# A change to a kernel

A Trainium2 kernel in raw Bass. Each change is traced through the code before it is run; then its result is given, and at the end why.

## The inputs

From the reference program:

~~~python
kernel_name = 'mk_vit_tower_cls_d1_tok_img1024_r4_82cc04'
~~~

The reference program's inputs, by name, type and shape:

~~~text
x: float32 [8, 1, 512, 256]
cls_tok: float32 [1, 1, 256]
L0_tok_w_qkv: float32 [768, 256]
L0_tok_b_qkv: float32 [768]
L0_tok_w_out: float32 [256, 256]
L0_tok_b_out: float32 [256]
L0_attn_a_params: float32 [128]
L0_attn_B_w: float32 [256, 256]
L0_attn_C_w: float32 [256, 256]
L0_attn_D: float32 [256]
L0_ffn_Wg_s: float32 [512, 256]
L0_ffn_Wu_s: float32 [512, 256]
L0_ffn_Wd_s: float32 [256, 512]
L0_ffn_Wg: float32 [8, 512, 256]
L0_ffn_Wu: float32 [8, 512, 256]
L0_ffn_Wd: float32 [8, 256, 512]
L0_ffn_Wr: float32 [8, 256]
L0_ffn_rb: float32 [8]
~~~

## The kernel

This version passes the check below. Parts that the changes do not touch are left out, as marked.

~~~python
from contextlib import ExitStack
import numpy as np
import concourse.bass as bass
from concourse import mybir
FP32 = mybir.dt.float32
BF16 = mybir.dt.bfloat16
I32 = mybir.dt.int32
U32 = mybir.dt.uint32
ALU = mybir.AluOpType
ACT = mybir.ActivationFunctionType
AX = mybir.AxisListType
P = 128
B, S, D = 8, 512, 256
DC = D // P
TT = S // P
H, HD = 16, 16
G = 4
NG = H // G
PARTS = 3
Q_PART = (0, 0, 0, 1, 1, 2)
K_PART = (0, 1, 2, 0, 1, 0)
KROWS = HD * len(Q_PART)
SROWS = KROWS + PARTS
VW = 2 * HD
E = 8
F = 512
FC = F // P
T1 = S + 1
ROWS = B * T1
CAP = (ROWS + P - 1) // P
RING = 8
TILES = -(-((2 * ROWS + E * (P - 1)) // P) // RING) * RING
SPARE = TILES - 2 * ROWS // P
SLOTS = (E * CAP + SPARE) * P
EPS = 1e-5
def short(ap):
    return ap.bitcast(mybir.dt.float32r)
def split_products(pe, out, lhs, rhs, start, stop):
    for n, (a, b) in enumerate(((0, 0), (0, 1), (1, 0))):
        mm = pe.matmul(out, short(lhs[a]), short(rhs[b]), start=(start and n == 0), stop=(stop and n == 2))
    return mm
def places(nc, ctx):
    def sb(name, shape, dtype):
        return ctx.enter_context(nc.sbuf_tensor(name, shape, dtype))
    def pb(name, shape, dtype):
        return ctx.enter_context(nc.psum_tensor(name, shape, dtype))
    def sem(name):
        return ctx.enter_context(nc.semaphore(name))
    return sb, pb, sem
def chain(eng, sem, start):
    count = [0]
    def link(instruction, wait=True):
        count[0] += 1
        instruction.then_inc(sem, 1)
        if wait:
            eng.wait_ge(sem, start + count[0])
    return link
def stage_qkv(nc, mem, dram):
    wqkv, bqk, bv = mem["wqkv"], mem["bqk"], mem["bv"]
    with ExitStack() as ctx:
        sb, pb, sem = places(nc, ctx)
        xt = mem["wu_e"][:, 0:2, :, :]
        qk_full, qk_rest = (mem["wu_e"][:, n:n + 2, :, :].rearrange("p e c n -> p (e c) n") for n in (2, 4))
        qk_parts = sb("qk_parts", [P, 4, PARTS, S], BF16)
        v_ones = sb("v_ones", [P, TT, H, VW], FP32)
        qk_ps = pb("qk_ps", [P, 4, S], FP32)
        v_ps = pb("v_ps", [P, 2, 2, D], FP32)
        fold_ps = pb("fold_ps", [P, 2, S], FP32)
        b_w, c_T = mem["mix_ud"][:, 0:2, :], mem["mix_ud"][:, 2:4, :]
        to_planes, from_planes = mem["mix_u"][:, 0:2, :], mem["mix_u"][:, 2:4, :]
        a_col = sb("a_col", [P, 1], FP32)
        sine = sb("sine", [P, P], FP32)
        before_f = sb("before_f", [P, P], FP32)
        lam = sb("lam", [P, 4], FP32)
        weights_in = sem("weights_in")
        x_in = [sem(f"x_in{n}") for n in range(2)]
        x_used = [sem(f"x_used{n}") for n in range(2)]
        qk_out = [sem(f"qk_out{n}") for n in range(4)]
        cut = [sem(f"cut{n}") for n in range(4)]
        parts_stored = [sem(f"parts_stored{n}") for n in range(4)]
        qk_made = sem("qk_made")
        v_half_made = sem("v_half_made")
        cut_step = sem("cut_step")
        v_step = sem("v_step")
        v_stored = sem("v_stored")
        ones_set = sem("ones_set")
        later_in = sem("later_in")
        omega_made = sem("omega_made")
        folded = sem("folded")
        lam_step = sem("lam_step")
        filled = sem("filled")
        block = ctx.enter_context(nc.Block())
        later_loads = mem["later_loads"] + [
            (a_col[:, :], dram["a_params"]), (sine[:, :], dram["sine"]), (b_w[:, :, :], dram["b_w"]),
            (c_T[:, :, :], dram["c_T"]), (to_planes[:, :, :], dram["to_planes"]),
            (from_planes[:, :, :], dram["from_planes"]), (before_f[:, :], dram["before"])]
        @block.gpsimd
        def _(pool):
            pool.memset(v_ones[:, :, :, :], 1.0).then_inc(ones_set, 1)
            with pool.Fori(0, B // 2) as i:
                for par in range(2):
                    pool.wait_ge(x_used[par], i)
                    pool.wait_ge(ones_set, 1)
                    pool.dma_start(xt[:, par, :, :], dram["xT"][bass.ds(2 * i + par, 1), :, :, :]
                                   .rearrange("b c p t -> p (b c) t")).then_inc(x_in[par], 16)
            pool.memset(mem["max_parts"][:, :, :], 0.0).then_inc(ones_set, 1)
            pool.wait_ge(ones_set, 2)
            pool.memset(mem["k_rows"][KROWS:SROWS, :, :, :], 1.0)
        @block.sync
        def _(sp):
            for dst, src in mem["first_loads"]:
                sp.dma_start(dst, src).then_inc(weights_in, 16)
            for dst, src in later_loads:
                sp.dma_start(dst, src).then_inc(later_in, 16)
            sp.dma_start(dram["table"][0:SLOTS, :].rearrange("(p n) c -> p (n c)", p=P),
                         dram["table_init"].rearrange("(p n) c -> p (n c)", p=P)).then_inc(filled, 16)
            sp.wait_ge(lam_step, 1)
            sp.dma_start(dram["x_rows"][ROWS:ROWS + P, :], mem["zeros"][:, :]).then_inc(filled, 16)
            sp.dma_start(dram["out"][ROWS:ROWS + P, :], mem["zeros"][:, :]).then_inc(filled, 16)
            def store(b):
                for j in range(4):
                    sp.wait_ge(cut[j], b + 1)
                    sp.dma_start(
                        dram["qk"][bass.ds(b, 1), j // 2, :, (j % 2) * P:(j % 2 + 1) * P, :]
                        .rearrange("b s p n -> p (b s) n"), qk_parts[:, j, :, :]).then_inc(parts_stored[j], 16)
                sp.wait_ge(v_step, TT * b + TT)
                sp.dma_start(dram["v"][bass.ds(b, 1), :, :].rearrange("b p n -> p (b n)"),
                             v_ones[:, :, :, :].rearrange("p t h w -> p (t h w)")).then_inc(v_stored, 16)
            with sp.Fori(0, B - 2) as b:
                store(b)
            for j in range(4):
                sp.wait_ge(parts_stored[j], 16)
            sp.wait_ge(v_stored, 16)
            load_unit(sp, mem, dram, 0, 0)
            store(B - 2)
            store(B - 1)
            for j in range(4):
                sp.wait_ge(parts_stored[j], 16 * B)
            sp.wait_ge(v_stored, 16 * B)
            sp.wait_ge(filled, 16 * 3)
        @block.tensor
        def _(pe):
            pe.wait_ge(weights_in, 16 * len(mem["first_loads"]))
            with pe.Fori(0, B // 2) as i:
                for par in range(2):
                    b = 2 * i + par
                    pe.wait_ge(x_in[par], 16 * i + 16)
                    for j in range(4):
                        pe.wait_ge(qk_out[j], b)
                        for c in range(DC):
                            mm = pe.matmul(qk_ps[:, j, :], wqkv[:, c, j * P:(j + 1) * P], xt[:, par, c, :],
                                           start=(c == 0), stop=(c == DC - 1))
                        mm.then_inc(qk_made, 1)
                    pe.wait_ge(v_step, TT * b)
                    for t in range(TT):
                        for c in range(DC):
                            mm = pe.matmul(v_ps[:, t // 2, t % 2, :], xt[:, par, c, t * P:(t + 1) * P],
                                           wqkv[:, c, 2 * D:3 * D], start=(c == 0), stop=(c == DC - 1))
                        if t == 1:
                            mm.then_inc(v_half_made, 1)
                    mm.then_inc(x_used[par], 1)
            pe.wait_ge(later_in, 16 * len(later_loads))
            for m in range(2):
                for c in range(2):
                    mm = pe.matmul(fold_ps[:, 0, m * D:(m + 1) * D], b_w[:, c, m * P:(m + 1) * P], to_planes[:, c, :],
                                   start=(c == 0), stop=(c == 1))
            mm.then_inc(folded, 1)
            for m in range(2):
                for c in range(2):
                    mm = pe.matmul(fold_ps[:, 1, m * D:(m + 1) * D], from_planes[:, c, m * P:(m + 1) * P], c_T[:, c, :],
                                   start=(c == 0), stop=(c == 1))
            mm.then_inc(folded, 1)
            pe.wait_ge(qk_out[0], B)
            pe.matmul(qk_ps[:, 0, 0:1], sine[:, :], a_col[:, :], start=True, stop=True).then_inc(omega_made, 1)
        @block.scalar
        def _(act):
            act.wait_ge(weights_in, 16 * len(mem["first_loads"]))
            with act.Fori(0, B) as b:
                for j in range(4):
                    act.wait_ge(cut[j], b)
                    act.wait_ge(qk_made, 4 * b + j + 1)
                    act.activation(qk_full[:, j, :], qk_ps[:, j, :], ACT.Identity,
                                   bias=bqk[:, j:j + 1]).then_inc(qk_out[j], 1)
            act.wait_ge(later_in, 16 * len(later_loads))
            act.activation(mem["identb"][:, :], mem["ident"][:, :], ACT.Copy)
            act.activation(mem["before"][:, :], before_f[:, :], ACT.Copy)
            for n, name in enumerate(("m1_T", "m2_T")):
                act.wait_ge(folded, n + 1)
                act.activation(mem[name][:, :, :], fold_ps[:, n, :].rearrange("p (m n) -> p m n", m=2), ACT.Copy)
        @block.vector
        def _(dve):
            dve.memset(mem["zeros"][:, :], 0.0)
            dve.memset(mem["minus_half"][:, :], -0.5)
            dve.memset(mem["all_ones"][:, :], 1.0)
            dve.memset(mem["ones_e"][:, :], 1.0)
            dve.memset(mem["cos"][:, 0:1], 1.0)
            dve.memset(mem["sin"][:, 0:1], 0.0).then_inc(lam_step, 1)
            dve.wait_ge(weights_in, 16 * len(mem["first_loads"]))
            dve.wait_ge(ones_set, 1)
            with dve.Fori(0, B // 2) as i:
                for par in range(2):
                    b = 2 * i + par
                    for j in range(4):
                        full, rest, parts = qk_full[:, j, :], qk_rest[:, j, :], qk_parts[:, j, :, :]
                        n = 12 * b + 3 * j
                        dve.wait_ge(parts_stored[j], 16 * b)
                        dve.wait_ge(qk_out[j], b + 1)
                        dve.tensor_copy(parts[:, 0, :], full).then_inc(cut_step, 1)
                        dve.wait_ge(cut_step, n + 1)
                        dve.tensor_tensor(rest, full, parts[:, 0, :], ALU.subtract).then_inc(cut_step, 1)
                        dve.wait_ge(cut_step, n + 2)
                        dve.tensor_copy(parts[:, 1, :], rest).then_inc(cut_step, 1)
                        dve.wait_ge(cut_step, n + 3)
                        dve.tensor_tensor(parts[:, 2, :], rest, parts[:, 1, :], ALU.subtract).then_inc(cut[j], 1)
                    dve.wait_ge(v_stored, 16 * b)
                    for t in range(TT):
                        if t < 2:
                            dve.wait_ge(v_half_made, b + 1)
                        else:
                            dve.wait_ge(x_used[par], i + 1)
                        dve.tensor_tensor(v_ones[:, t, :, 0:HD],
                                          v_ps[:, t // 2, t % 2, :].rearrange("p (h d) -> p h d", h=H),
                                          bv[:, :].rearrange("p (h d) -> p h d", h=H), ALU.add).then_inc(v_step, 1)
            w, w2, den, num = (lam[:, n:n + 1] for n in range(4))
            power = mem["power"]
            link = chain(dve, lam_step, 1)
            dve.wait_ge(omega_made, 1)
            link(dve.tensor_copy(w, qk_ps[:, 0, 0:1]))
            link(dve.tensor_tensor(w2, w, w, ALU.mult))
            link(dve.tensor_scalar(den, w2, 1.0, None, ALU.add))
            link(dve.reciprocal(den, den))
            link(dve.tensor_scalar(num, w2, -1.0, 1.0, ALU.mult, ALU.add))
            link(dve.tensor_tensor(power[:, 0, 0:1], num, den, ALU.mult))
            link(dve.tensor_scalar(w, w, -2.0, None, ALU.mult))
            link(dve.tensor_tensor(power[:, 0, 1:2], w, den, ALU.mult))
LOADS = 2 * len(Q_PART) + 1
def load_unit(sp, mem, dram, b, g, v_used=None):
    q_rows, k_rows, v_unit, done = mem["q_rows"], mem["k_rows"], mem["v_unit"], mem["unit_in"][g]
    for which, rows, order in ((0, q_rows, Q_PART), (1, k_rows, K_PART)):
        for n, s in enumerate(order):
            sp.dma_start(rows[HD * n:HD * (n + 1), g, :, :],
                         dram["qk"][bass.ds(b, 1), which, s, G * HD * g:G * HD * (g + 1), :]
                         .rearrange("b (h d) n -> d (b h) n", h=G)).then_inc(done, 16)
    if v_used is not None:
        sp.wait_ge(v_used, b)
    sp.dma_start(v_unit[:, g, :, :, :].rearrange("p t h w -> p t (h w)"),
                 dram["v"][bass.ds(b, 1), :, :].rearrange("b p (t n) -> p (b t) n", t=TT)
                 [:, :, G * VW * g:G * VW * (g + 1)]).then_inc(done, 16)
def raise_powers(pool, link, mem, scratch, k):
    cos, sin, power = mem["cos"], mem["sin"], mem["power"]
# ... lines 251 to 253 left out
    for to, part, by in ((0, cos, pc), (1, sin, ps), (2, cos, ps), (3, sin, pc)):
        link(pool.tensor_tensor(scratch[:, to, 0:m], part[:, 0:m], by.to_broadcast([P, m]), ALU.mult))
    link(pool.tensor_tensor(cos[:, n:n + m], scratch[:, 0, 0:m], scratch[:, 1, 0:m], ALU.subtract))
    link(pool.tensor_tensor(sin[:, n:n + m], scratch[:, 2, 0:m], scratch[:, 3, 0:m], ALU.add))
    if n < S:
        link(pool.tensor_tensor(scratch[:, 4, 0:2], power[:, k, :], power[:, k, :], ALU.mult))
        link(pool.tensor_tensor(power[:, k + 1, 0:1], scratch[:, 4, 0:1], scratch[:, 4, 1:2], ALU.subtract))
        link(pool.tensor_tensor(scratch[:, 4, 2:3], pc, ps, ALU.mult))
        link(pool.tensor_tensor(power[:, k + 1, 1:2], scratch[:, 4, 2:3], scratch[:, 4, 2:3], ALU.add))
def stage_attention(nc, mem, dram):
    ident, identb = mem["ident"], mem["identb"]
    with ExitStack() as ctx:
        sb, pb, sem = places(nc, ctx)
        q_rows, k_rows, v_unit, unit_in = (mem[n] for n in ("q_rows", "k_rows", "v_unit", "unit_in"))
        max_parts = mem["max_parts"]
        probs = mem["probs"]
        neg_max = sb("neg_max", [P, 2, G * TT], FP32)
        neg_rest = sb("neg_rest", [P, G * TT], FP32)
        max_rows = sb("max_rows", [PARTS * G * TT, P], BF16)
        heads_T = sb("heads_T", [P, S], FP32)
        row_sum = sb("row_sum", [P, TT, G], FP32)
        heads = mem["heads"]
        turned_by = sb("turned_by", [P, 5, S // 2], FP32)
        by_query = pb("by_query", [P, 4, S], FP32)
        by_key = pb("by_key", [P, 2, S], FP32)
        pv = pb("pv", [P, S], FP32)
        turned = pb("turned", [P, S], FP32)
        unit_used = [sem(f"unit_used{n}") for n in range(NG)]
        max_in = [sem(f"max_in{n}") for n in range(NG)]
        exp_done = [sem(f"exp_done{n}") for n in range(2)]
        split_step = sem("split_step")
        power_step = sem("power_step")
        query_scored = sem("query_scored")
        max_taken = sem("max_taken")
        max_split = sem("max_split")
        max_turned = sem("max_turned")
        max_copied = sem("max_copied")
        key_scored = sem("key_scored")
        pv_copied = sem("pv_copied")
        heads_turned = sem("heads_turned")
        sum_inv = sem("sum_inv")
        heads_done = sem("heads_done")
        heads_stored = mem["heads_stored"]
        first_in = sem("first_in")
        block = ctx.enter_context(nc.Block())
        turned_max = turned[:, 0:P // 2].bitcast(BF16)
        LAST = B - 1
        @block.gpsimd
        def _(pool):
            def split_max(b, g):
                u, rows = NG * b + g, neg_max[:, g % 2, :]
                pool.wait_ge(max_taken, G * TT // 2 * (u + 1))
                pool.wait_ge(max_turned, u)
                pool.sem_inc(split_step)
                pool.tensor_copy(max_parts[:, 0, :], rows).then_inc(max_split, 1)
                pool.wait_ge(max_split, 4 * u + 1)
                pool.tensor_tensor(neg_rest[:, :], rows, max_parts[:, 0, :], ALU.subtract).then_inc(max_split, 1)
                pool.wait_ge(max_split, 4 * u + 2)
                pool.sem_inc(split_step)
                pool.tensor_copy(max_parts[:, 1, :], neg_rest[:, :]).then_inc(max_split, 1)
                pool.wait_ge(max_split, 4 * u + 3)
                pool.tensor_tensor(max_parts[:, 2, :], neg_rest[:, :], max_parts[:, 1, :],
                                   ALU.subtract).then_inc(max_split, 1)
            def place_max(b, g):
                pool.wait_ge(max_copied, NG * b + g + 1)
                pool.sem_inc(split_step)
                pool.dma_start(q_rows[KROWS:SROWS, g, :, :].rearrange("s h (t p) -> s (h t) p", t=TT),
                               max_rows[:, :]).then_inc(max_in[g], 16)
            def batch(b):
                for g in range(NG):
                    b1, g1 = b + (g + 1) // NG, (g + 1) % NG
                    if not (isinstance(b1, int) and b1 > LAST):
                        place_max(b1, g1)
                    b2, g2 = b + (g + 2) // NG, (g + 2) % NG
                    if not (isinstance(b2, int) and b2 > LAST):
                        split_max(b2, g2)
            link = chain(pool, power_step, 0)
            for g in range(2):
                split_max(0, g)
                for k in range(2 * g, 2 * g + 2):
                    raise_powers(pool, link, mem, turned_by, k)
                if g == 0:
                    place_max(0, 0)
            for g in range(NG):
                place_max((g + 1) // NG, (g + 1) % NG)
                b2, g2 = (g + 2) // NG, (g + 2) % NG
                split_max(b2, g2)
                for k in ((4, 5), (6, 7), (8,), (9,))[g]:
                    raise_powers(pool, link, mem, turned_by, k)
            with pool.Fori(1, LAST) as b:
                batch(b)
            batch(LAST)
        @block.sync
        def _(sp):
            def reload_unit(b, g):
                sp.wait_ge(key_scored, G * TT * (NG * b + g - NG + 1))
                load_unit(sp, mem, dram, b, g, unit_used[g])
            def store_heads(b):
                sp.wait_ge(heads_done, NG * b + NG)
                sp.dma_start(dram["heads"][bass.ds(b, 1), :, :].rearrange("b p n -> p (b n)"),
                             heads[:, :, :].rearrange("p t n -> p (t n)")).then_inc(heads_stored, 16)
            for g in range(1, NG):
                load_unit(sp, mem, dram, 0, g)
            with sp.Fori(1, B) as b:
                for g in range(NG):
                    reload_unit(b, g)
                store_heads(b - 1)
            sp.dma_start(mem["heads_in"][:, :, :].rearrange("p t n -> p (t n)"), dram["heads"][0, :, :]).then_inc(first_in, 16)
            sp.wait_ge(first_in, 16)
            store_heads(LAST)
        def before(b, g):
            return (b, g - 1) if g else (b - 1, NG - 1)
        def key_tile(j):
            return j // 8 * 2 + j % 2
        LATE_PV = {3: 2, 7: 3}
        EARLY_PV = {11: 0, 15: 1}
        QUERIES = (1, 2, 1, 0)
        @block.tensor
        def _(pe):
            def score_by_query(b, g, k):
                h, t = k // TT, k % TT
                pairs = (NG * b + g) * (G * TT // 2) + k // 2
                if k % 2 == 0 and not (isinstance(pairs, int) and pairs < 2):
                    pe.wait_ge(max_taken, pairs - 1)
                pe.matmul(by_query[:, k % 4, :],
                          q_rows[0:KROWS, g, h, t * P:(t + 1) * P], k_rows[0:KROWS, g, h, :],
                          start=True, stop=True).then_inc(query_scored, 1)
            def score_by_key(b, g, j):
                kt, h = key_tile(j), j // 2 % G
                pe.wait_ge(exp_done[j % 2], G * TT // 2 * (NG * b + g) + j // 2)
                pe.matmul(by_key[:, j % 2, :], k_rows[0:SROWS, g, h, kt * P:(kt + 1) * P],
                          q_rows[0:SROWS, g, h, :], start=True, stop=True).then_inc(key_scored, 1)
            def add_pv(b, g, kt):
                u = NG * b + g
                if kt == 0:
                    pe.wait_ge(pv_copied, u)
                if kt % 2 == 0:
                    for buf in range(2):
                        pe.wait_ge(exp_done[buf], G * TT // 2 * u + G + 2 * kt)
                for h in range(G):
                    mm = pe.matmul(pv[VW * h:VW * (h + 1), :], v_unit[:, g, kt, h, :],
                                   probs[:, G * (kt // 2) + h, kt % 2, :], start=(kt == 0), stop=(kt == TT - 1))
                if kt == TT - 1:
                    mm.then_inc(unit_used[g], 1)
            def turn_max(b, g):
                u = NG * b + g
                pe.wait_ge(max_split, 4 * u + 4)
                if not (isinstance(u, int) and u < 3):
                    pe.wait_ge(heads_done, u - 2)
                pe.transpose(turned_max, max_parts[:, :, :].rearrange("p s n -> p (s n)"),
                             identb[:, :]).then_inc(max_turned, 1)
            def turn_heads(b, g, maxima):
                pe.wait_ge(pv_copied, NG * b + g + 1)
                if maxima:
                    pe.wait_ge(max_copied, NG * b + g + 3)
                else:
                    pe.wait_ge(heads_done, NG * b + g)
                for t in range(TT):
                    mm = pe.transpose(turned[:, t * P:(t + 1) * P], heads_T[:, t * P:(t + 1) * P], ident[:, :])
                mm.then_inc(heads_turned, 1)
            def unit(b, g):
                b2, g2 = b + (g + 2) // NG, (g + 2) % NG
                ahead = not (isinstance(b2, int) and b2 > LAST)
                b1, g1 = b + (g + 1) // NG, (g + 1) % NG
                next_max = not (isinstance(b1, int) and b1 > LAST)
                prev = not (isinstance(b, int) and b == 0 and g == 0)
                bp, gp = before(b, g)
                if ahead:
                    pe.wait_ge(unit_in[g2], 16 * LOADS * (b2 + 1))
                pe.wait_ge(max_in[g], 16 * (b + 1))
                k = 0
                for j in range(G * TT):
                    score_by_key(b, g, j)
                    for _ in range(QUERIES[j % 4]):
                        if ahead:
                            score_by_query(b2, g2, k)
                        k += 1
                    if j == 1 and next_max:
                        turn_max(b1, g1)
                    if j == 9 and prev:
                        turn_heads(bp, gp, next_max)
                    if j in LATE_PV and prev:
                        add_pv(bp, gp, LATE_PV[j])
                    if j in EARLY_PV:
                        add_pv(b, g, EARLY_PV[j])
            for g in range(2):
                pe.wait_ge(unit_in[g], 16 * LOADS)
                for k in range(G * TT):
                    score_by_query(0, g, k)
                    if g == 1 and k == 3:
                        turn_max(0, 0)
            for g in range(NG):
                unit(0, g)
            with pe.Fori(1, LAST) as b:
                for g in range(NG):
                    unit(b, g)
            for g in range(NG):
                unit(LAST, g)
            for kt in LATE_PV.values():
                add_pv(LAST, NG - 1, kt)
            turn_heads(LAST, NG - 1, False)
        @block.vector
        def _(dve):
            def take_max(b, g, n):
                u = NG * b + g
                if n == 0 and not (isinstance(u, int) and u < 2):
                    dve.wait_ge(max_split, 4 * (u - 1))
                dve.wait_ge(query_scored, u * G * TT + 2 * n + 2)
                dve.tensor_reduce(neg_max[:, g % 2, 2 * n:2 * n + 2], by_query[:, 2 * (n % 2):2 * (n % 2) + 2, :], AX.X,
                                  ALU.max, negate=True).then_inc(max_taken, 1)
            def normalise(b, g):
                u = NG * b + g
                cols = turned[:, :].rearrange("p (t h w) -> p t h w", t=TT, h=G)
                dve.wait_ge(heads_turned, u + 1)
                dve.reciprocal(row_sum[:, :, :], cols[:, :, :, HD]).then_inc(sum_inv, 1)
                dve.wait_ge(sum_inv, u + 1)
                if g == 0:
                    dve.wait_ge(heads_stored, 16 * b)
                dve.tensor_tensor(heads[:, :, G * HD * g:G * HD * (g + 1)].rearrange("p t (h w) -> p t h w", h=G),
                                  cols[:, :, :, 0:HD],
                                  row_sum[:, :, :].unsqueeze(3).to_broadcast([P, TT, G, HD]),
                                  ALU.mult).then_inc(heads_done, 1)
            def unit(b, g):
                b2, g2 = b + (g + 2) // NG, (g + 2) % NG
                ahead = not (isinstance(b2, int) and b2 > LAST)
                prev = not (isinstance(b, int) and b == 0 and g == 0)
                for n in range(G * TT // 2):
                    if ahead:
                        take_max(b2, g2, n)
                    if n == 5 and prev:
                        normalise(*before(b, g))
            for g in range(2):
                for n in range(G * TT // 2):
                    take_max(0, g, n)
            for g in range(NG):
                unit(0, g)
            with dve.Fori(1, LAST) as b:
                for g in range(NG):
                    unit(b, g)
            for g in range(NG):
                unit(LAST, g)
            normalise(LAST, NG - 1)
        @block.scalar
        def _(act):
            def copy_max(b, g):
                u = NG * b + g
                act.wait_ge(max_turned, u + 1)
                if not (isinstance(u, int) and u < 1):
                    bp, gp = before(b, g)
                    act.wait_ge(max_in[gp], 16 * bp + 16)
                act.activation(max_rows[:, :], turned_max[0:PARTS * G * TT, :], ACT.Copy).then_inc(max_copied, 1)
            def exponentials(b, g, j):
                act.wait_ge(key_scored, G * TT * (NG * b + g) + j + 1)
                act.activation(probs[:, key_tile(j) // 2 * G + j // 2 % G, j % 2, :], by_key[:, j % 2, :], ACT.Exp,
                               scale=float(HD) ** -0.5).then_inc(exp_done[j % 2], 1)
            def copy_pv(b, g):
                act.wait_ge(unit_used[g], b + 1)
                act.wait_ge(heads_turned, NG * b + g)
                act.activation(heads_T[:, :], pv[:, :], ACT.Copy).then_inc(pv_copied, 1)
            def unit(b, g):
                b1, g1 = b + (g + 1) // NG, (g + 1) % NG
                for j in range(G * TT):
                    exponentials(b, g, j)
                    if j == 1 and not (isinstance(b1, int) and b1 > LAST):
                        copy_max(b1, g1)
                    if j == 7 and not (isinstance(b, int) and b == 0 and g == 0):
                        copy_pv(*before(b, g))
            copy_max(0, 0)
            for g in range(NG):
                unit(0, g)
            with act.Fori(1, LAST) as b:
                for g in range(NG):
                    unit(b, g)
            for g in range(NG):
                unit(LAST, g)
            copy_pv(LAST, NG - 1)
# ... lines 530 to 543 left out
TOP_STEPS = 14
# ... lines 545 to 551 left out
SLOT_STEPS = 8
POOL_CUTS = ((0, 1, 2), (11, 14))
DVE_CUTS = ((3, 4), (5, 6, 7, 8, 9, 10, 12, 13, 15))
def shorten_weights(act, mem, n):
    w, part = (mem[("wg_" if n < E else "wu_") + name] for name in ("e", "short"))
    act.activation(short(part[:, n % E, :, :]), w[:, n % E, :, :], ACT.Copy).then_inc(mem["ev_cut"]["shortened"], 1)
def cut_weights(eng, mem, n):
    w, part, rest = (mem[("wg_" if n < E else "wu_") + name] for name in ("e", "short", "rest"))
    eng.wait_ge(mem["ev_cut"]["shortened"], n + 1)
    return eng.tensor_tensor(short(rest[:, n % E, :, :]), w[:, n % E, :, :], part[:, n % E, :, :], ALU.subtract)
def stage_mix(nc, mem, dram):
    ident = mem["ident"]
    with ExitStack() as ctx:
        sb, pb, sem = places(nc, ctx)
# ... lines 566 to 614 left out
        def _(sp):
            def step(b, par, prev, this, nxt):
                if nxt:
                    sp.wait_ge(mem["heads_stored"], 16 * B)
                    sp.wait_ge(ev["heads_turned"], b + 1)
                    sp.dma_start(heads[:, :, :].rearrange("p t n -> p (t n)"),
                                 dram["heads"][bass.ds(b + 1, 1), :, :].rearrange("b p n -> p (b n)")
                                 ).then_inc(ev["heads_in"], 16)
                if not prev:
                    for name, rows, done in (("x_rows", cls_u2, "cls_h2"), ("out", cls_h, "cls_done")):
                        sp.wait_ge(ev[done], 2 if name == "x_rows" else 1)
                        sp.dma_start(dram[name][0:ROWS, :].rearrange("(b t) n -> b t n", t=T1)[:, 0, :],
                                     rows[0:B, :]).then_inc(ev["cls_stored"], 16)
                if this:
                    for name in ("wg_e", "wu_e", "wd_e"):
                        sp.dma_start(mem[name][:, bass.ds(b, 1), :, :], dram[name][:, bass.ds(b, 1), :, :]
                                     ).then_inc(mem["experts_in"], 16)
                    sp.wait_ge(ev["u2_done"], b + 1)
                    sp.dma_start(dram["x_rows"][bass.ds(T1 * b + 1, S), :].rearrange("(t p) n -> p t n", p=P),
                                 u[:, :, :]).then_inc(ev["u2_stored"], 16)
                if prev:
                    sp.wait_ge(ev["acc_done"], 2 * b)
                    sp.dma_start(out_rows[bass.ds(T1 * b - T1 + 1, S), :].rearrange("(t p) n -> p t n", p=P),
                                 h2[:, 1 - par, :, :]).then_inc(ev["acc_stored"], 16)
            batches(sp, step)
            sp.wait_ge(ev["u2_stored"], 16 * B)
        @block.gpsimd
        def _(pool):
            def inverse_deviation(b, which):
                pool.wait_ge(ev[f"stats{which}"], b + 1)
                pool.tensor_tensor(rstd[:, :], mv[:, :, 1], mem["minus_half"][:, 0:TT], ALU.pow).then_inc(ev[f"pow{which}"], 1)
# ... lines 646 to 688 left out
        def _(act):
# ... lines 690 to 693 left out
            def copy_turned(to, b, turned, copied):
                act.wait_ge(ev[turned], b + 1)
                act.activation(to[:, :, :], turn[:, :, :], ACT.Copy).then_inc(ev[copied], 1)
            def class_copy(n, to, bank):
                act.wait_ge(ev["cls_turned"], n + 1)
                act.activation(to, cls_ps[bank][:, 0:D].rearrange("p (c n) -> p c n", c=2), ACT.Copy).then_inc(ev["cls_copied"], 1)
            def step(b, par, prev, this, nxt):
                if this:
# ... lines 702 to 874 left out
        def _(dve):
# ... lines 876 to 898 left out
            def normalise(b, rows, which):
                dve.wait_ge(ev[f"pow{which}"], b + 1)
                for t in range(TT):
                    last = dve.tensor_scalar(u[:, t, :], rows[:, t, :], mv[:, t, 0:1], rstd[:, t:t + 1],
                                             ALU.subtract, ALU.mult)
                last.then_inc(ev["u_done" if which == 1 else "u2_done"], 1)
            def place(j):
# ... lines 906 to 921 left out
            def step(b, par, prev, this, nxt):
# ... lines 923 to 934 left out
                if this:
# ... lines 936 to 942 left out
                    scan(dve.tensor_tensor_scan(state[:, 1, :], back[:, 2, :], back[:, 3, :], mem["state0"][:, 1:2],
                                                ALU.add, ALU.subtract))
                if this:
                    dve.tensor_tensor(back[:, 0, :], state[:, 0, :], cos, ALU.mult)
# ... lines 947 to 949 left out
                    dve.wait_ge(ev["y_made"], 2 * b)
                    scan(dve.tensor_tensor(hidden[:, 0, :], back[:, 0, :], back[:, 1, :], ALU.subtract), wait=False)
                    dve.tensor_tensor(hidden[:, 1, :], back[:, 2, :], back[:, 3, :], ALU.add).then_inc(ev["state_done"], 1)
                if not prev:
# ... lines 954 to 989 left out
            def class_norm(n, to, done):
# ... lines 991 to 993 left out
                dve.wait_ge(ev["cls_pow"], n + 1)
                dve.tensor_scalar(to, cls_h, cls_mv[:, n, 0:1], cls_rstd[:, n:n + 1], ALU.subtract, ALU.mult).then_inc(ev[done], 1)
            def class_mix():
                class_norm(0, cls_u, "cls_u")
# ... lines 998 to 1006 left out
            def class_bias():
                dve.wait_ge(ev["cls_logits"], 1)
                dve.tensor_tensor(cls_probs[:, 0, :], cls_ps[0][:, 0:E], mem["rb_row"][:, :], ALU.add).then_inc(ev["cls_biased"], 1)
# ... lines 1010 to 1035 left out
def list_tiles(dve, link, mem, scratch):
# ... lines 1037 to 1039 left out
    index = mem["tile_index"][:, 0:TILES]
    link(dve.tensor_tensor(counts[:, :], mem["next_slot"][:, :], mem["slot0"][:, :], ALU.subtract))
    link(dve.tensor_tensor(over, counts[:, :].unsqueeze(2).to_broadcast([P, E, CAP]),
                           mem["tile_rows"][:, 0:CAP].unsqueeze(1).to_broadcast([P, E, CAP]), ALU.is_gt))
# ... lines 1044 to 1054 left out
def stage_experts(nc, mem, dram):
    ident = mem["ident"]
    R = RING
    X = 4
    with ExitStack() as ctx:
        sb, pb, sem = places(nc, ctx)
# ... lines 1061 to 1082 left out
        LOOPS = TILES // R
        @block.sync
        def _(sp):
            def load_slot(i, r):
                q = sp.value_load(tile_i[0:1, 0, bass.ds(R * i + r, 1)], min_val=0, max_val=SLOTS // P - 1)
                sp.dma_start(slot[:, r, :], dram["table"][bass.ds(q * P, P), :]).then_inc(slot_in[r], 16)
            for r in range(R):
                load_slot(0, r)
            with sp.Fori(0, LOOPS - 1) as i:
                for r in range(R):
                    sp.wait_ge(y_added, 16 * (R * i + r + 1))
                    load_slot(i + 1, r)
            sp.wait_ge(y_added, 16 * TILES)
        @block.gpsimd
        def _(pool):
            def gather(i, r):
                pool.wait_ge(slot_in[r % R], 16 * (i + r // R) + 16)
                if not (isinstance(i, int) and i == 0 and r < X):
                    pool.wait_ge(ev["x_turned"], R * i + r - X + 1)
                pool.sem_inc(ev["dma_begun"])
                pool.indirect_dma_start(
                    out=x_in[:, r % X, :], out_offset=None, in_=dram["x_rows"],
                    in_offset=bass.IndirectOffsetOnAxis(ap=slot[:, r % R, 0:1].bitcast(U32), axis=0)
                ).then_inc(x_gathered[r % X], 16)
            def add(i, r):
                pool.wait_ge(ev["y_done"], R * i + r + 1)
                pool.wait_ge(y_added, 16 * (R * i + r))
                pool.sem_inc(ev["dma_begun"])
                pool.indirect_dma_start(
                    out=dram["out"], in_=y[:, r % 2, :], in_offset=None, compute_op=ALU.add,
                    out_offset=bass.IndirectOffsetOnAxis(ap=slot[:, r, 0:1].bitcast(U32), axis=0)
                ).then_inc(y_added, 16)
            pool.wait_ge(mem["acc_stored"], 16 * B)
            for r in range(X):
                gather(0, r)
            for n in POOL_CUTS[1]:
                cut_weights(pool, mem, n).then_inc(mem["ev_cut"]["pool"], 1)
                pool.wait_ge(mem["ev_cut"]["pool"], len(POOL_CUTS[0]) + POOL_CUTS[1].index(n) + 1)
            with pool.Fori(0, LOOPS - 1) as i:
                for r in range(R):
                    add(i, r)
                    gather(i, r + X)
            for r in range(R):
                add(LOOPS - 1, r)
                if r < R - X:
                    gather(LOOPS - 1, r + X)
        @block.tensor
        def _(pe):
# ... lines 1131 to 1153 left out
            def down(i, r, e):
                pe.wait_ge(ev["aT_copied"], R * i + r + 1)
                pe.wait_ge(ev["y_done"], R * i + max(r - 1, 0))
                for m in range(FC):
                    mm = pe.matmul(ps_y[:, r % 2, 0:D], acts_T[:, m, :], mem["wd_e"][:, bass.ds(e, 1), m, :],
                                   start=(m == 0), stop=(m == FC - 1))
                mm.then_inc(ev["down_made"], 1)
            def expert(t):
                return pe.value_load(tile_i[0:1, 1, bass.ds(t, 1)], min_val=0, max_val=E - 1)
# ... lines 1163 to 1187 left out
        def _(act):
            def silu(t, par):
                act.wait_ge(ev["gate_made"], t + 1)
                if not (isinstance(t, int) and t == 0):
                    act.wait_ge(ev["acts_done"], t - 1)
                act.activation(gate[:, par, :], ps_up[:, par, 0, :], ACT.Silu).then_inc(ev["silu"], 1)
            def body(i, last):
                for r in range(R):
                    t, par = R * i + r, r % 2
                    if not (last and r == R - 1):
                        silu(t + 1, 1 - par)
                    act.wait_ge(ev["acts_turned"], t + 1)
                    act.wait_ge(ev["down_made"], t)
                    act.activation(acts_T[:, :, :], ps_a[:, :].rearrange("p (m n) -> p m n", m=FC),
                                   ACT.Copy).then_inc(ev["aT_copied"], 1)
            for n in range(E, 2 * E):
                if n == 2 * E - 1:
                    act.wait_ge(mem["acc_stored"], 16 * B)
                shorten_weights(act, mem, n)
            silu(0, 0)
            with act.Fori(0, LOOPS - 1) as i:
                body(i, False)
            body(LOOPS - 1, True)
        @block.vector
        def _(dve):
            def copy_x(t, par):
                dve.wait_ge(ev["x_turned"], t + 1)
                if not (isinstance(t, int) and t < 2):
                    dve.wait_ge(ev["up_made"], t - 1)
                turned = ps_x[:, 0:D].rearrange("p (c n) -> p c n", c=DC)
                dve.tensor_copy(short(x_T[:, par, :, :]), turned).then_inc(ev["xT_copied"], 1)
                dve.wait_ge(ev["xT_copied"], t + 1)
                dve.tensor_tensor(short(x_rest[:, par, :, :]), turned, x_T[:, par, :, :], ALU.subtract).then_inc(ev["x_cut"], 1)
            def act(t, par):
                dve.wait_ge(ev["silu"], t + 1)
                dve.wait_ge(ev["up_made"], t + 1)
                if not (isinstance(t, int) and t == 0):
                    dve.wait_ge(ev["acts_turned"], t - 1)
                dve.tensor_tensor(acts[:, par, :], gate[:, par, :], ps_up[:, par, 1, :], ALU.mult).then_inc(ev["acts_done"], 1)
            def weigh(i, r):
                dve.wait_ge(ev["down_made"], R * i + r + 1)
                if not (isinstance(i, int) and i == 0 and r < 2):
                    dve.wait_ge(y_added, 16 * (R * i + r - 1))
                dve.tensor_scalar(y[:, r % 2, :], ps_y[:, r % 2, 0:D], slot[:, r, 1:2].bitcast(FP32), None,
                                  ALU.mult).then_inc(ev["y_done"], 1)
            def body(i, last):
                for r in range(R):
                    t, par = R * i + r, r % 2
                    if not (last and r >= R - 2):
                        copy_x(t + 2, par)
                    if not (last and r == R - 1):
                        act(t + 1, 1 - par)
                    weigh(i, r)
            for n in DVE_CUTS[1]:
                cut_weights(dve, mem, n).then_inc(mem["ev_cut"]["dve"], 1)
            copy_x(0, 0)
            copy_x(1, 1)
            act(0, 0)
            body(0, False)
            with dve.Fori(1, LOOPS - 1) as i:
                body(i, False)
            body(LOOPS - 1, True)
INPUTS = ("x", "cls_tok", "L0_tok_w_qkv", "L0_tok_b_qkv", "L0_tok_w_out", "L0_tok_b_out", "L0_attn_a_params",
          "L0_attn_B_w", "L0_attn_C_w", "L0_attn_D", "L0_ffn_Wg_s", "L0_ffn_Wu_s", "L0_ffn_Wd_s", "L0_ffn_Wg",
          "L0_ffn_Wu", "L0_ffn_Wd", "L0_ffn_Wr", "L0_ffn_rb")
def laid_out(x, cls_tok, w_qkv, b_qkv, w_out, b_out, a_params, b_w, c_w, d, wg_s, wu_s, wd_s, wg, wu, wd, wr, rb):
    def chunks(w):
        return w.reshape(-1, P, w.shape[-1]).transpose(1, 0, 2)
    def experts(w):
        return w.transpose(0, 2, 1).reshape(E, -1, P, w.shape[1]).transpose(2, 0, 1, 3)
    w = w_qkv.reshape(H, 3, HD, D).transpose(3, 1, 0, 2).reshape(D, 3 * D)
    bias = b_qkv.reshape(H, 3, HD).transpose(1, 0, 2).reshape(3, D)
    return {
        "xT": x.reshape(B, S, D).transpose(0, 2, 1).reshape(B, DC, P, S), "cls": cls_tok.reshape(1, D),
        "wqkv": chunks(w), "bqk": bias[:2].reshape(4, P).T, "bv": bias[2:3], "wo_T": chunks(w_out.T),
        "bo": b_out.reshape(1, D), "a_params": a_params.reshape(P, 1), "b_w": chunks(b_w), "c_T": chunks(c_w.T),
        "d": d.reshape(1, D), "wg_s": chunks(wg_s.T), "wu_s": chunks(wu_s.T), "wd_s": chunks(wd_s.T),
        "wg_e": experts(wg), "wu_e": experts(wu), "wd_e": experts(wd), "wr_T": chunks(wr.T), "rb": rb.reshape(1, E),
    }
def constants():
# ... lines 1268 to 1280 left out
    return {
# ... lines 1282 to 1287 left out
        "iota_e": np.tile(np.arange(E, dtype=f32), (P, 1)),
        "slot0": np.tile(np.arange(E, dtype=f32) * CAP * P, (P, 1)),
# ... lines 1290 to 1293 left out
        "tile_index": np.tile(np.arange(TILES, dtype=f32), (P, 1)),
        "tile_rows": np.tile(np.arange(TILES, dtype=f32) * P, (P, 1)),
    }
def program(nc, dram):
    with ExitStack() as ctx:
        sb, _, sem = places(nc, ctx)
        mem = {"experts_in": sem("experts_in"), "heads_stored": sem("heads_stored"), "acc_stored": sem("acc_stored"),
               "ev_cut": {n: sem("weights_" + n) for n in ("shortened", "dve", "pool")}}
        def row(name):
            return dram[name].to_broadcast([P, dram[name].shape[1]])
# ... lines 1304 to 1307 left out
            "iota_e": ([P, E], dram["iota_e"]), "slot0": ([P, E], dram["slot0"]), "first": ([P, 1], dram["first"]),
            "spare": ([P, 2], dram["spare"]), "cls_ids": ([P, 1], dram["cls_ids"]),
            "cls_h": ([P, D], row("cls")), "row_id": ([P, TT], dram["row_first"]),
            "tile_index": ([P, TILES], dram["tile_index"]), "tile_rows": ([P, TILES], dram["tile_rows"]),
        }
        others = (
                ("identb", [P, P], BF16), ("before", [P, P], BF16), ("all_ones", [P, P], BF16), ("ones_e", [P, E], FP32),
                ("m1_T", [P, DC, D], FP32), ("m2_T", [P, 2, D], FP32), ("cos", [P, T1], FP32), ("sin", [P, T1], FP32),
                ("power", [P, 11, 2], FP32), ("state0", [P, 2], FP32), ("zeros", [P, D], FP32),
                ("minus_half", [P, TT], FP32),
                ("best", [P, TT, 2], FP32), ("hot", [P, TT, 2, E], FP32), ("eq", [P, TT, E], FP32), ("key", [P, TT, E], FP32),
                ("least", [P, TT], FP32), ("pos", [P, TT, E], FP32), ("slot_f", [P, TT, 2], FP32),
                ("slot_i", [P, TT, 2], I32), ("pay", [P, TT, 2, 2], I32), ("next_slot", [P, E], FP32),
                ("max_parts", [P, P // (G * TT), G * TT], BF16))
        for name, shape, dtype in (("ident", [P, P], FP32), ("wd_e", [P, E, FC, D], FP32), ("tile_i", [P, 2, TILES], I32)):
            mem[name] = sb("k_" + name, shape, dtype)
        with ExitStack() as later:
            for name in ("wg_rest", "wu_rest", "wg_short", "wu_short"):
                mem[name] = later.enter_context(nc.sbuf_tensor(name, [P, E, DC, F], FP32))
        until_cut = ctx.enter_context(ExitStack())
        for name in ("wg_e", "wu_e"):
            mem[name] = until_cut.enter_context(nc.sbuf_tensor("k_" + name, [P, E, DC, F], FP32))
        until_mixed = ctx.enter_context(ExitStack())
        sb2, _, _ = places(nc, until_mixed)
        for name in ("heads_in", "mix_heads_T", "mix_h", "mix_u_T", "mix_state", "mix_hidden", "mix_ud", "mix_u"):
            mem[name] = sb2("k_" + name, [P, TT, D], FP32)
        for name, shape, dtype in [(name, shape, FP32) for name, (shape, _) in kept.items()] + list(others):
            if name not in mem:
                mem[name] = sb2("k_" + name, shape, dtype)
        rows = mem["wg_e"][:, :, :, :].bitcast(BF16).rearrange("p g c (a s) -> p g (c a) s", s=S)
        mem["q_rows"], mem["k_rows"] = rows[:, 0:NG, :, :], rows[:, NG:2 * NG, :, :]
        mem["probs"] = mem["wu_e"][:, :, :, :]
        mem["heads"] = mem["wd_e"][:, 2, :, :]
        mem["v_unit"] = mem["wd_e"][:, 0:2, :, :].rearrange("p e m n -> p (e m n)").rearrange(
            "p (g t h w) -> p g t h w", g=NG, t=TT, h=G)
        loads = [(mem[name][tuple(slice(None) for _ in shape)], src) for name, (shape, src) in kept.items()]
        mem["later_loads"] = loads
        with ExitStack() as first:
            sb1, _, _ = places(nc, first)
            for name, shape in (("wqkv", [P, DC, 3 * D]), ("bqk", [P, 4]), ("bv", [P, D])):
                mem[name] = sb1("k_" + name, shape, FP32)
            mem["unit_in"] = [sem(f"unit_in{n}") for n in range(NG)]
            mem["first_loads"] = [(mem["wqkv"][:, :, :], dram["wqkv"]), (mem["bqk"][:, :], dram["bqk"]),
                                  (mem["bv"][:, :], row("bv"))]
            stage_qkv(nc, mem, dram)
        stage_attention(nc, mem, dram)
        stage_mix(nc, mem, dram)
        until_mixed.close()
        until_cut.close()
        stage_experts(nc, mem, dram)
def kernel(**inputs):
    import concourse.bacc as _bacc
    from concourse.bass_utils import run_bass_kernel_spmd as _run
    arrays = dict(constants(), **laid_out(*(np.asarray(inputs[name]) for name in INPUTS)))
    arrays = {name: np.ascontiguousarray(a) for name, a in arrays.items()}
    nc = _bacc.Bacc("TRN2", target_bir_lowering=False, num_devices=1)
    dram = {name: nc.dram_tensor("in_" + name, a.shape, mybir.dt.from_np(a.dtype), kind="ExternalInput").ap()
            for name, a in arrays.items()}
    for name, shape, dtype in (
            ("qk", (B, 2, PARTS, D, S), BF16), ("v", (B, P, TT * H * VW), FP32), ("heads", (B, P, TT * D), FP32),
            ("x_rows", (ROWS + P, D), FP32), ("table", (SLOTS + 2 * P, 2), I32)):
        dram[name] = nc.dram_tensor("kept_" + name, shape, dtype, kind="Internal").ap()
    dram["out"] = nc.dram_tensor("out_rows", (ROWS + P, D), FP32, kind="ExternalOutput").ap()
    program(nc, dram)
    result = _run(nc, [{"in_" + name: a for name, a in arrays.items()}], core_ids=[0])
    return result.results[0]["out_rows"][:ROWS].reshape(B, T1, D)
~~~

## The check

Each version is built for the chip and then run in the instruction-level simulator with its race detector on. The run must end, and the outputs must be finite and agree with the reference within bounds. A version can fail by a data race, a semaphore race, a deadlock, NaN or inf, wrong values, a read of memory that it has not written, or a refusal by the build. The simulator fills memory that was never written with NaN and refuses most reads of bytes that still belong to an earlier tile. The race detector takes semaphore waits and drains, with what follows from them, as order. Queue order serves between TensorE's matmuls and transposes, except in the row-tile case below; on another engine it does not order a compute instruction's write after an earlier compute instruction's read, whatever the distance. It also counts as data races, when nothing orders them, two engines on one PSUM bank and 32-partition quadrant, reads included; two matmuls from different row tiles of one tiling mode into one bank and quadrant; and two Pool instructions in which different Q7 cores both read or both write the same 16 partitions, the cores being counted from each operand's start partition. A wait on an engine's compute instruction covers its earlier compute instructions. Most reads of SBUF or PSUM bytes last written under another tensor's name are refused, padding included.

## Change 1, to the kernel above

~~~diff
--- before.py
+++ after.py
@@ -21,7 +21,8 @@
 K_PART = (0, 1, 2, 0, 1, 0)
 KROWS = HD * len(Q_PART)
 SROWS = KROWS + PARTS
-VW = 2 * HD
+VW = HD + 1
+PV_ROWS = 32
 E = 8
 F = 512
 FC = F // P
@@ -60,7 +61,7 @@
     with ExitStack() as ctx:
         sb, pb, sem = places(nc, ctx)
         xt = mem["wu_e"][:, 0:2, :, :]
-        qk_full, qk_rest = (mem["wu_e"][:, n:n + 2, :, :].rearrange("p e c n -> p (e c) n") for n in (2, 4))
+        qk_rest = mem["wu_e"][:, 2:4, :, :].rearrange("p e c n -> p (e c) n")
         qk_parts = sb("qk_parts", [P, 4, PARTS, S], BF16)
         v_ones = sb("v_ones", [P, TT, H, VW], FP32)
         qk_ps = pb("qk_ps", [P, 4, S], FP32)
@@ -80,7 +81,8 @@
         parts_stored = [sem(f"parts_stored{n}") for n in range(4)]
         qk_made = sem("qk_made")
         v_half_made = sem("v_half_made")
-        cut_step = sem("cut_step")
+        high_made = sem("high_made")
+        middle_made = sem("middle_made")
         v_step = sem("v_step")
         v_stored = sem("v_stored")
         ones_set = sem("ones_set")
@@ -175,12 +177,20 @@
         @block.scalar
         def _(act):
             act.wait_ge(weights_in, 16 * len(mem["first_loads"]))
+            def high_part(b, j):
+                act.wait_ge(parts_stored[j], 16 * b)
+                act.wait_ge(qk_made, 4 * b + j + 1)
+                act.activation(qk_parts[:, j, 0, :], qk_ps[:, j, :], ACT.Identity,
+                               bias=bqk[:, j:j + 1]).then_inc(high_made, 1)
+            def middle_part(b, j):
+                act.wait_ge(qk_out[j], b + 1)
+                act.activation(qk_parts[:, j, 1, :], qk_rest[:, j, :], ACT.Copy).then_inc(middle_made, 1)
             with act.Fori(0, B) as b:
-                for j in range(4):
-                    act.wait_ge(cut[j], b)
-                    act.wait_ge(qk_made, 4 * b + j + 1)
-                    act.activation(qk_full[:, j, :], qk_ps[:, j, :], ACT.Identity,
-                                   bias=bqk[:, j:j + 1]).then_inc(qk_out[j], 1)
+                high_part(b, 0)
+                for j in range(1, 4):
+                    high_part(b, j)
+                    middle_part(b, j - 1)
+                middle_part(b, 3)
             act.wait_ge(later_in, 16 * len(later_loads))
             act.activation(mem["identb"][:, :], mem["ident"][:, :], ACT.Copy)
             act.activation(mem["before"][:, :], before_f[:, :], ACT.Copy)
@@ -197,21 +207,23 @@
             dve.memset(mem["sin"][:, 0:1], 0.0).then_inc(lam_step, 1)
             dve.wait_ge(weights_in, 16 * len(mem["first_loads"]))
             dve.wait_ge(ones_set, 1)
+            def rest(b, j):
+                dve.wait_ge(cut[j], b)
+                dve.wait_ge(high_made, 4 * b + j + 1)
+                dve.scalar_tensor_tensor(qk_rest[:, j, :], qk_ps[:, j, :], bqk[:, j:j + 1], qk_parts[:, j, 0, :],
+                                         ALU.add, ALU.subtract).then_inc(qk_out[j], 1)
+            def low_part(b, j):
+                dve.wait_ge(middle_made, 4 * b + j + 1)
+                dve.tensor_tensor(qk_parts[:, j, 2, :], qk_rest[:, j, :], qk_parts[:, j, 1, :],
+                                  ALU.subtract).then_inc(cut[j], 1)
             with dve.Fori(0, B // 2) as i:
                 for par in range(2):
                     b = 2 * i + par
-                    for j in range(4):
-                        full, rest, parts = qk_full[:, j, :], qk_rest[:, j, :], qk_parts[:, j, :, :]
-                        n = 12 * b + 3 * j
-                        dve.wait_ge(parts_stored[j], 16 * b)
-                        dve.wait_ge(qk_out[j], b + 1)
-                        dve.tensor_copy(parts[:, 0, :], full).then_inc(cut_step, 1)
-                        dve.wait_ge(cut_step, n + 1)
-                        dve.tensor_tensor(rest, full, parts[:, 0, :], ALU.subtract).then_inc(cut_step, 1)
-                        dve.wait_ge(cut_step, n + 2)
-                        dve.tensor_copy(parts[:, 1, :], rest).then_inc(cut_step, 1)
-                        dve.wait_ge(cut_step, n + 3)
-                        dve.tensor_tensor(parts[:, 2, :], rest, parts[:, 1, :], ALU.subtract).then_inc(cut[j], 1)
+                    rest(b, 0)
+                    for j in range(1, 4):
+                        rest(b, j)
+                        low_part(b, j - 1)
+                    low_part(b, 3)
                     dve.wait_ge(v_stored, 16 * b)
                     for t in range(TT):
                         if t < 2:
@@ -295,6 +307,7 @@
         heads_done = sem("heads_done")
         heads_stored = mem["heads_stored"]
         first_in = sem("first_in")
+        pv_zeroed = sem("pv_zeroed")
         block = ctx.enter_context(nc.Block())
         turned_max = turned[:, 0:P // 2].bitcast(BF16)
         LAST = B - 1
@@ -391,7 +404,7 @@
                     for buf in range(2):
                         pe.wait_ge(exp_done[buf], G * TT // 2 * u + G + 2 * kt)
                 for h in range(G):
-                    mm = pe.matmul(pv[VW * h:VW * (h + 1), :], v_unit[:, g, kt, h, :],
+                    mm = pe.matmul(pv[PV_ROWS * h:PV_ROWS * h + VW, :], v_unit[:, g, kt, h, :],
                                    probs[:, G * (kt // 2) + h, kt % 2, :], start=(kt == 0), stop=(kt == TT - 1))
                 if kt == TT - 1:
                     mm.then_inc(unit_used[g], 1)
@@ -442,6 +455,7 @@
                     score_by_query(0, g, k)
                     if g == 1 and k == 3:
                         turn_max(0, 0)
+            pe.wait_ge(pv_zeroed, 1)
             for g in range(NG):
                 unit(0, g)
             with pe.Fori(1, LAST) as b:
@@ -482,6 +496,7 @@
                         take_max(b2, g2, n)
                     if n == 5 and prev:
                         normalise(*before(b, g))
+            dve.memset(pv[:, :], 0.0).then_inc(pv_zeroed, 1)
             for g in range(2):
                 for n in range(G * TT // 2):
                     take_max(0, g, n)
@@ -1338,7 +1353,7 @@
         mem["q_rows"], mem["k_rows"] = rows[:, 0:NG, :, :], rows[:, NG:2 * NG, :, :]
         mem["probs"] = mem["wu_e"][:, :, :, :]
         mem["heads"] = mem["wd_e"][:, 2, :, :]
-        mem["v_unit"] = mem["wd_e"][:, 0:2, :, :].rearrange("p e m n -> p (e m n)").rearrange(
+        mem["v_unit"] = mem["wd_e"][:, 0:2, :, :].rearrange("p e m n -> p (e m n)")[:, 0:NG * TT * G * VW].rearrange(
             "p (g t h w) -> p g t h w", g=NG, t=TT, h=G)
         loads = [(mem[name][tuple(slice(None) for _ in shape)], src) for name, (shape, src) in kept.items()]
         mem["later_loads"] = loads
~~~

### Trace

1. The hunks, in order.
 - Constants: `VW` goes from 32 to 17, `PV_ROWS = 32`. `v_ones`, DRAM `v`, `load_unit` and `v_unit` take the new width.
 - Buffers: `qk_full` goes; `qk_rest` moves from `wu_e[:, 4:6]` to `wu_e[:, 2:4]`.
 - Semaphores: `cut_step` goes, `high_made` and `middle_made` come.
 - ACT: `high_part` writes part 0 from `qk_ps`, and `middle_part` writes part 1 from `qk_rest`.
 - DVE: `rest` reads `qk_ps` and part 0 and increments `qk_out[j]`; `low_part` writes part 2 and increments `cut[j]`.
 - Attention: `pv_zeroed`; PV outputs at `pv[32h:32h+17]`; a PE wait; a DVE memset of `pv`.
 - `v_unit` is a view of the first 1088 elements of `wd_e[:, 0:2]`.

2. Shapes for `VW = 17`. `v_ones` holds 4*16*17 = 1088 elements per partition, and DRAM `v` has `TT * H * VW` = 1088, so the store matches. In `load_unit`, `(t n)` with t=4 gives n=272. The slice `G * VW * g` is 68g to 68g+68, ending at 272 for g=3. The destination `p t (h w)` is [128, 4, 68], the same shape. `NG * TT * G * VW` = 1088 is within the 2048 elements of `wd_e[:, 0:2]`, and `heads` at `wd_e[:, 2]` stays apart. The pool memset writes 1.0 everywhere and DVE overwrites `0:HD`, so column 16 stays one.

3. Do the consumers of the head layout still find 32 per head? `cols` is `turned` split as `(t h w)` with t=4, h=4, so w = 512/16 = 32. The PV outputs start at partitions 0, 32, 64, 96. After the transposes, head h occupies columns 32h to 32h+31, with values at 0..15 and the row sum at 16. `cols[:, :, :, HD]` is the ones column's product. The values agree with the old layout.

4. Rows 17..31 of each quadrant are not written by the matmuls, yet `copy_pv` reads `pv[:, :]` and the transposes carry all 128 rows. A NaN there would be read by `copy_pv`. `dve.memset(pv[:, :], 0.0)` covers all rows under the name `pv`, fp32 into PSUM, which VectorE may write. Could a later `start=True` destroy the zeros? The Trainium skill's PSUM page states that `first_mm` clears bits, not data, and that data on the inactive partitions is untouched. Nothing ever writes rows 17..31 again, so they remain 0.0 through all 32 units. The page's warning about stale data under set bits would matter only for a matmul naming those rows; every PV matmul names 17 rows.

5. Ordering of that memset. The PE's `pe.wait_ge(pv_zeroed, 1)` stands before `unit(0, 0)`, whose first `add_pv` is at j=11. Before it, PE writes only `by_query` and `turned`, other banks. ACT's first read of `pv` waits for `unit_used[0] >= 1`, incremented by a matmul after the PE's wait. The memset is the first DVE instruction in the block and waits for nothing, so no cycle arises. Against the previous stage, bank 6 was `fold_ps[:, 0]`, read by ACT at its end. The block boundary separates them: `identb`, written by ACT in that stage, is read by PE in this one with no semaphore of its own, so the boundary carries that kind of order too.

6. Operand legality of the PV matmul: stationary [128, 17] contiguous fp32, moving [128, 512], output 17 partitions from 32h, one bank. The four groups start in four different quadrants, so one group's `start=True` does not clear another's bits. All use the full 128 contraction rows, hence one row tile.

7. QKV, first trip b=0, j=0. PE fills bank 0 and `qk_made` = 1. ACT waits `parts_stored[0] >= 0` and `qk_made >= 1`, writes part 0, `high_made` = 1. DVE waits `cut[0] >= 0` and `high_made >= 1`, then writes `qk_rest[:, 0]`, `qk_out[0]` = 1. ACT, after `high_part(0, 1)`, waits `qk_out[0] >= 1`, writes part 1, `middle_made` = 1. DVE, after `rest(0, 1)`, waits `middle_made >= 1` and writes part 2, `cut[0]` = 1. ACT issues h0 h1 m0 h2 m1 h3 m2 m3; DVE issues r0 r1 l0 r2 l1 r3 l2 l3. Each r(j) needs h(j), each m(j) needs r(j), each l(j) needs m(j), and all are issued in compatible order.

8. Does DVE read its own result unguarded? `low_part` reads `qk_rest` written by `rest` on the same engine, and the VectorE page warns that the DRAIN gives no safety. The chain `qk_out[j]` to ACT to `middle_made` lies between, so a semaphore path orders it.

9. PSUM bank j. ACT reads, then DVE reads after `high_made >= 4b+j+1`. PE rewrites after `qk_out[j] >= b`, incremented by the DVE read of batch b-1, itself after the ACT read. At b=4, j=2: DVE needs `high_made >= 19`, which is ACT's h2 of that batch; PE needed `qk_out[2] >= 4`. No two engines meet in a bank. The final `qk_ps[:, 0, 0:1]` matmul waits for `qk_out[0] >= 8`, the last DVE read of bank 0.

10. Reuse of parts. DVE lost its wait on `parts_stored[j]`. Is part 2 overwritten while its store reads? ACT waits `parts_stored[j] >= 16 * b` before `high_part(b, j)`; DVE's `rest(b, j)` waits for that instruction, and `low_part(b, j)` follows through `middle_made`. Parts 0 and 1 are written by ACT after the same wait. DVE's old read of part 0 precedes `cut[j] = b`, which the store waited for. The next store on the same semaphore needs `cut[j] >= b+2`, after the previous store's 16 have been awaited by ACT, so two increments cannot mix.

11. Reuse of `qk_rest[:, j]`: `rest(b, j)` waits `cut[j] >= b`, after `low_part(b-1, j)`, which had waited for ACT's `middle_part(b-1, j)`. Both readers are done. `wu_e` 2:4 does not touch `xt` at 0:2.

12. Progress across batches. At b=1, ACT's h0 needs `parts_stored[0] >= 16`: SP stores the three parts of j=0 of batch 0 right after `cut[0] >= 1`. SP then waits `v_step >= 4`, which DVE reaches after its four V adds, needing only `v_half_made`, `x_used` and `v_stored >= 0`. PE's V matmuls need `v_step >= 0`. At b=7, SP reaches `store(7)` after `load_unit`, whose source was awaited. The totals are `high_made` = `middle_made` = 32 and `cut[j]` = 8. No wait refers to removed `cut_step`.

13. The new DVE instruction computes (`qk_ps` + bias) - part 0: one PSUM tensor, one SBUF bf16 tensor, a [P, 1] fp32 scalar, SBUF output. The one-PSUM-input rule holds, and every operand starts at partition 0. The sum is fp32, as ACT's was. ACT's bf16 outputs go to SBUF, so the narrow PSUM write warning does not apply. The three parts still sum to the full value.

14. Weighing. SBUF shrinks and PSUM is unchanged. Some middle lines of the later stages are not printed, but no printed line there uses `VW` or the removed names. The riskiest new access is the ACT read of `pv` rows 17..31, closed by `dve.memset(pv[:, :], 0.0)` with `pe.wait_ge(pv_zeroed, 1)`. The second is DVE's part 2 write without its own DMA wait, closed through `high_made`. The forecast is a pass; the residual risk lies in the builder's treatment of the 17-row output and the new instruction.

Verdict before the run: it passes the check (chance of passing: 90 in 100).

### Result

The version passed the check.

## Why change 1 passed

A near version read memory that it had not written, or went out of bounds:

~~~text
RuntimeError: Attempt to read data for psum tensor pv (id: 6) accessed memory that's potentially conflicting with
  - fold_ps (line 47, 
~~~

From that version to this one:

~~~diff
--- before.py
+++ after.py
@@ -308,4 +308,5 @@
         heads_stored = mem["heads_stored"]
         first_in = sem("first_in")
+        pv_zeroed = sem("pv_zeroed")
         block = ctx.enter_context(nc.Block())
         turned_max = turned[:, 0:P // 2].bitcast(BF16)
@@ -455,4 +456,5 @@
                     if g == 1 and k == 3:
                         turn_max(0, 0)
+            pe.wait_ge(pv_zeroed, 1)
             for g in range(NG):
                 unit(0, g)
@@ -495,4 +497,5 @@
                     if n == 5 and prev:
                         normalise(*before(b, g))
+            dve.memset(pv[:, :], 0.0).then_inc(pv_zeroed, 1)
             for g in range(2):
                 for n in range(G * TT // 2):
~~~

The easiest place to break is PSUM rows 17 to 31 of each 32-row group in `pv`. `PV_ROWS * h:PV_ROWS * h + VW` makes each matmul write 17 rows, while `copy_pv` still reads all of `pv[:, :]` and `turn_heads` transposes all 128 rows of `heads_T`. The first seven banks are filled in order, so `pv` lies on the bank that `fold_ps[:, 0, :]` used in `stage_qkv`.

The near version lacks the memset, the semaphore and the PE wait. Its run was refused with a read of `pv` "potentially conflicting with" `fold_ps`. The message does not give the instruction; likely it is the `copy_pv` activation. The rule comes from the check: most reads of bytes last written under another tensor's name are refused.

`dve.memset(pv[:, :], 0.0)` puts every row under the name `pv`, and `pe.wait_ge(pv_zeroed, 1)` keeps the first PV matmul, and through `unit_used` the first ACT read, behind it. The zeros outlast all 32 units because no later matmul names those rows, and the PSUM page says `first_mm` clears bits, not data.

In the QKV stage, DVE no longer waits on `parts_stored[j]` itself before it writes part 2 in `low_part`; `high_part` on ACT holds that wait, and `high_made` and `middle_made` carry it over.

The trace in hindsight. The forecast was right. Step 4 decided it, with step 5 for the order: it asked who writes rows 17 to 31 before `copy_pv` and closed that with the memset. It gave NaN as the danger; the near version's run shows the refusal takes the form of bytes still belonging to `fold_ps`, the tensor step 5 places on that bank. The pass settles, for the simulator, the two doubts left in step 14: the builder accepts the 17-row output and `scalar_tensor_tensor` with one PSUM input. Step 5's reliance on the block boundary rests on how the passing code treats `identb`. Behaviour on a chip is not run.

To carry over. When a matmul's output is narrowed but a later copy still reads the whole PSUM tensor, check who writes the skipped rows under that name, and that the write is ordered before the first matmul and read.
